# A change to a kernel

A Trainium2 kernel in raw Bass. Each change is traced through the code before it is run; then its result is given, and at the end why.

## The inputs

From the reference program:

~~~python
kernel_name = 'mk_prb_d2_jaxref_r4_2d12f4'
~~~

The reference program's inputs, by name, type and shape:

~~~text
L0_attn_x: float32 [1, 2048, 512]
L0_attn_Wqkv: float32 [512, 1536]
L0_attn_bqkv: float32 [1536]
L0_attn_Wo: float32 [512, 512]
L0_attn_bo: float32 [512]
L0_ffn_Wg: float32 [2, 512]
L0_ffn_W0a: float32 [1024, 512]
L0_ffn_b0a: float32 [1024]
L0_ffn_W0b: float32 [512, 1024]
L0_ffn_b0b: float32 [512]
L0_ffn_W1a: float32 [1024, 512]
L0_ffn_b1a: float32 [1024]
L0_ffn_W1b: float32 [512, 1024]
L0_ffn_b1b: float32 [512]
L1_attn_log_decay: float32 [16]
L1_attn_Wq: float32 [512, 512]
L1_attn_Wk: float32 [512, 512]
L1_attn_Wv: float32 [512, 512]
L1_attn_Wo: float32 [512, 512]
L1_attn_Wg1: float32 [512, 32]
L1_attn_Wg2: float32 [32, 512]
L1_attn_norm_w: float32 [512]
L1_ffn_w1: float32 [1408, 512]
L1_ffn_w2: float32 [1408, 512]
L1_ffn_w3: float32 [512, 1408]
~~~

## The kernel

This version passes the check below. Parts that the changes do not touch are left out, as marked.

~~~python
from contextlib import ExitStack
import numpy as np
import concourse.bass as bass
from concourse import mybir
F32 = mybir.dt.float32
F32R = mybir.dt.float32r
BF16 = mybir.dt.bfloat16
U32, I32 = mybir.dt.uint32, mybir.dt.int32
ALU = mybir.AluOpType
ACT = mybir.ActivationFunctionType
AX = mybir.AxisListType
P = 128
T = 2048
D = 512
KT = D // P
CH = 512
NCH = T // CH
NH = 16
HD = D // NH
HPG = P // HD
TT = CH // P
QT = T // P
NT = QT + 1
FH = 1024
FT = FH // P
GH = 1408
# ... lines 27 to 32 stand in the diff
    def __enter__(self):
        return self
    def __exit__(self, *a):
        self.stack.__exit__(*a)
        self.nc.clear_and_free_semaphores(self.sems)
        self.nc.all_engine_barrier()
    def sb(self, name, shape, dt=F32):
        return self.stack.enter_context(self.nc.sbuf_tensor(f"{self.name}_{name}", shape, dt))
    def ps(self, name, shape):
        return self.stack.enter_context(self.nc.psum_tensor(f"{self.name}_{name}", shape, F32))
    def sem(self, name):
        self.sems.append(self.nc.alloc_semaphore(f"{self.name}_{name}"))
        return self.sems[-1]
    def block(self):
        return self.stack.enter_context(self.nc.Block())
class Chain:
    def __init__(self, eng, sem, base):
        self.eng, self.sem, self.base, self.n = eng, sem, base, 0
    def link(self, ins):
# ... lines 52 to 59 left out
        for par in range(2):
# ... lines 61 to 69 left out
class WeightSplit:
    def __init__(self, st, width, pieces, depth=4, stage=None):
        if stage is None:
            stage = [st.sb(f"wstage{i}", [P, width])[:] for i in range(depth)]
        self.pieces, self.stage, self.depth = pieces, stage, len(stage)
        self.loaded = [st.sem(f"w_loaded{i}") for i in range(self.depth)]
        self.hi_done = st.sem("w_hi_done")
        self.lo_done = st.sem("w_lo_done")
# ... lines 78 to 102 left out
class Quantizer:
    WIDTH = GH // 2
    PIECES = D * GH // P // WIDTH
    def __init__(self, st, weights):
        self.weights = weights
        self.raw = [st.sb(f"q_raw{i}", [P, self.WIDTH]) for i in range(2)]
        self.below, self.above = st.sb("q_below", [P, self.WIDTH]), st.sb("q_above", [P, self.WIDTH])
        self.out = st.sb("q_out", [P, self.WIDTH], F32R)
        self.total, self.thr = st.sb("q_total", [P, P]), st.sb("q_thr", [P, 2])
        self.loaded = [st.sem(f"q_loaded{i}") for i in range(2)]
        self.summed, self.moved, self.thr_set = st.sem("q_summed"), st.sem("q_moved"), st.sem("q_thr_set")
        self.cut, self.made, self.stored = st.sem("q_cut"), st.sem("q_made"), st.sem("q_stored")
    def run(self, pool):
        pieces = [0, 0]
        adds = [0]
        def step(ins):
            ins.then_inc(self.summed, 1)
            adds[0] += 1
            pool.wait_ge(self.summed, adds[0])
# ... lines 122 to 135 left out
        for j, (w_d, q_d, sums_d) in enumerate(self.weights):
# ... lines 137 to 163 left out
            for k in range(self.PIECES):
                n = j * self.PIECES + k
                pool.wait_ge(self.loaded[k % 2], pieces[k % 2] * 16)
                if n:
                    pool.wait_ge(self.made, n)
# ... lines 169 to 175 left out
                pool.tensor_tensor(self.out[:], self.above[:], self.below[:], ALU.subtract).then_inc(self.made, 1)
                pool.wait_ge(self.made, n + 1)
# ... lines 178 to 190 left out
    chain.link(dve.scalar_tensor_tensor(out=tmp, in0=var, scalar=eps, in1=tmp, op0=ALU.add, op1=ALU.mult))
    chain.link(dve.tensor_scalar(tmp, tmp, -0.5, 1.5, ALU.mult, ALU.add))
    chain.link(dve.tensor_tensor(out, out, tmp, ALU.mult))
class TokenNorm:
    LINKS = 5
    def __init__(self, st, x, xh, xl, ident, turned_out, eps, raw=None):
        self.raw = x if raw is None else raw
        self.x, self.xh, self.xl, self.ident, self.out, self.eps = x, xh, xl, ident, turned_out, eps
        self.halves = st.sb("ln_halves", [P, TT, 6])
        self.mv = [st.sb(f"ln_mv{i}", [P, TT, 2]) for i in range(2)]
        self.root, self.inv, self.tmp = (st.sb(n, [P, TT]) for n in ("ln_root", "ln_inv", "ln_tmp"))
        self.halved, self.counted = st.sem("ln_halved"), st.sem("ln_counted")
        self.root_ready, self.newton = st.sem("ln_root_ready"), st.sem("ln_newton")
        self.normed, self.turned = st.sem("ln_normed"), st.sem("ln_turned")
        self.xh_ready, self.xl_ready = st.sem("ln_xh_ready"), st.sem("ln_xl_ready")
# ... lines 206 to 229 left out
    def turn(self, pe, c):
        if c:
            pe.wait_ge(self.xl_ready, c * KT)
        for t in range(TT):
            pe.wait_ge(self.normed, c * TT + t + 1)
            for k in range(KT):
                ins = pe.transpose(self.out[:, k, t * P:(t + 1) * P], self.x[c % 2][:, t, k * P:(k + 1) * P], self.ident)
# ... lines 237 to 240 left out
        act.activation(self.xh[c % 2][:, k, :], self.out[:, k, :], ACT.Copy).then_inc(self.xh_ready, 1)
    def low(self, dve, c, k):
        dve.wait_ge(self.xh_ready, c * KT + k + 1)
        dve.tensor_tensor(self.xl[c % 2][:, k, :], self.out[:, k, :], self.xh[c % 2][:, k, :].bitcast(F32),
                          ALU.subtract).then_inc(self.xl_ready, 1)
class Early:
# ... lines 247 to 253 stand in the diff
def load_queries(eng, q, p, t, qh_d, ql_d, aq_d, arrived):
    rows = slice(p * 2 * HD, (p + 1) * 2 * HD)
    for b, q_d in enumerate((qh_d, ql_d, qh_d)):
        eng.dma_start(q[b * HD:(b + 1) * HD, :, t].bitcast(F32),
                      q_d[rows, t].rearrange("(h f) t -> f h t", h=2)).then_inc(arrived, 16)
    eng.dma_start(q[QROWS:SROWS, :, t].bitcast(F32),
                  aq_d[p * 8:p * 8 + 8, t].rearrange("(h r) t -> r h t", h=2)).then_inc(arrived, 16)
def load_keys(eng, k, p, t, kh_d, kl_d, ak_d, arrived):
    rows = slice(p * 2 * HD, (p + 1) * 2 * HD)
    for b, k_d in enumerate((kh_d, kh_d, kl_d)):
        eng.dma_start(k[b * HD:(b + 1) * HD, :, t].bitcast(F32),
                      k_d[rows, t].rearrange("(h f) t -> f h t", h=2)).then_inc(arrived, 16)
# ... lines 266 to 268 left out
def normed_qkv_stage(nc, early, w_d, bqk_d, bv_d, x_d, cst_d, wg_d, diff, xn_d, qh_d, ql_d, kh_d, kl_d, v_d, alibi):
    NQK, NP = 2 * KT, 2 * KT + TT
    STATS_AT, ROOT_AT, NORM_AT, GATES_AT, TURN_AT, HIGH_AT, LOW_AT = 0, 1, 2, 4, 5, 6, 7
    with Stage(nc, "qkv") as st:
# ... lines 273 to 276 left out
        ident, eps = early.cst[:, 0, :], st.sb("eps", [P, 1])
# ... lines 278 to 280 left out
        wg, product = st.sb("wg", [P, 2, D]), st.sb("product", [P, D])
# ... lines 282 to 292 left out
        made, taken = st.sem("made"), st.sem("taken")
# ... lines 294 to 299 left out
        block = st.block()
        @block.sync
        def _(sp):
# ... lines 303 to 310 left out
            sp.dma_start(early.cst[:], cst_d).then_inc(ident_in, 16)
# ... lines 312 to 339 left out
        def _(pe):
            pe.wait_ge(ident_in, 16)
            norm.turn(pe, 0)
            for c in range(NCH):
                pe.wait_ge(norm.xl_ready, (c + 1) * KT)
                for m in range(NP):
# ... lines 346 to 360 left out
                    last.then_inc(made, 1)
# ... lines 362 to 364 left out
        def _(act):
            def xn_high(c):
                if c >= 2:
                    act.wait_ge(made, (c - 1) * NP)
# ... lines 369 to 393 left out
        def _(dve):
# ... lines 395 to 402 left out
            def gates(c):
                for t in range(TT):
# ... lines 405 to 408 left out
                    dve.tensor_tensor_reduce(out=product[:], in0=x[c % 2][:, t, :], in1=wg[:, 0, :], scale=1.0, scalar=0.0,
                                             op0=ALU.mult, op1=ALU.add, accum_out=diff[:, n:n + 1]).then_inc(gated, 1)
            dve.memset(eps[:], LN_EPS).then_inc(eps_set, 1)
            norm.stats(dve, 0, first_tile)
            norm.normalize(dve, 0)
# ... lines 414 to 420 stand in the diff
            dve.wait_ge(wg_ready, 1)
            gates(0)
            dve.wait_ge(b_in, 32)
            for c in range(NCH):
                for m in range(NP):
                    dve.wait_ge(made, c * NP + m + 1)
                    if m < NQK:
# ... lines 428 to 430 left out
                        dve.tensor_scalar(full[:, m % 4, :], acc[:, m % 4, :], bqk[:, m:m + 1],
                                          float(HD) ** -0.5 if m < KT else 1.0,
# ... lines 433 to 451 left out
        @block.gpsimd
        def _(pool):
            ws.lo_all(pool)
            for j, (src, dst) in enumerate(alibi):
                rows = rounded[0:src.shape[0], :]
                pool.dma_start(rows.bitcast(F32), src).then_inc(al_in, 16)
                pool.wait_ge(al_in, 16 * j + 16)
                pool.tensor_copy(rows, rows.bitcast(F32)).then_inc(al_rounded, 1)
                pool.wait_ge(al_rounded, j + 1)
                pool.dma_start(dst, rows.bitcast(F32)).then_inc(al_stored, 16)
                pool.wait_ge(al_stored, 16 * j + 16)
QROWS, SROWS, KROWS = 3 * HD, 3 * HD + 4, 3 * HD + 6
MAIN = [(c, kt) for c in range(NCH) for kt in range(TT * (c + 1))]
UNITS = [(t, g) for t in range(QT) for g in range(t // TT + 1)]
# ... lines 466 to 473 stand in the diff
def unit_span(t, g):
# ... lines 475 to 487 stand in the diff
        self.idx, self.take = st.sb("idx", [P, NT], U32), st.sb("take", [P, NT], U32)
        self.f0, self.f1, self.expert = st.sb("f0", [P, NT]), st.sb("f1", [P, NT]), st.sb("expert", [P, NT], I32)
class Router:
    PAD, PARTS = 16, 5
    def __init__(self, st, rt, room, cst_d, ids_d, dump_d, idx_d, out):
        self.rt, self.cst_d, self.ids_d, self.dump_d, self.idx_d, self.out = rt, cst_d, ids_d, dump_d, idx_d, out
        cst, work = room
        self.cst = cst[:, 0:2 * P + NT + QT]
        self.tri, self.ones = cst[:, 0:P], cst[:, P:2 * P]
        self.starts, self.token = cst[:, 2 * P:2 * P + NT], cst[:, 2 * P + NT:2 * P + NT + QT]
        n = self.PARTS * (self.PAD + QT)
        self.counts_all = work[:, 0:n]
        self.counts = work[:, 0:n].rearrange("p (a b) -> p a b", a=self.PARTS)
        self.rank, self.place = work[:, n:n + NT], work[:, n + NT:n + NT + QT]
        self.base = work[:, n + 2 * NT:n + 2 * NT + 1]
        self.ids, self.pos = st.sb("ids", [P, QT], U32), st.sb("pos", [P, QT], U32)
        self.cst_in, self.ids_in = st.sem("route_cst_in"), st.sem("route_ids_in")
        self.cleared, self.counted = st.sem("route_cleared"), st.sem("route_counted")
        self.ranked, self.rank_taken = st.sem("route_ranked"), st.sem("route_rank_taken")
        self.step, self.placed = st.sem("route_step"), st.sem("route_placed")
        self.filled, self.scattered, self.idx_in = st.sem("route_filled"), st.sem("route_scattered"), st.sem("route_idx_in")
    def load(self, eng):
        eng.dma_start(self.cst, self.cst_d).then_inc(self.cst_in, 16)
# ... lines 511 to 530 left out
    def places(self, dve):
        rt, first = self.rt, self.counts[:, 0, self.PAD:]
        dve.wait_ge(self.ranked, 1)
        dve.tensor_copy(self.rank, self.out[:, 0:NT]).then_inc(self.rank_taken, 1)
        dve.wait_ge(self.rank_taken, 1)
        rank = self.rank[:, 0:QT]
        chain = Chain(dve, self.step, 0)
        chain.link(dve.tensor_scalar(rt.f0[:], self.starts, self.rank[:, QT:NT], None, ALU.is_lt))
        chain.link(dve.tensor_scalar(rt.f1[:], rt.f0[:], -1.0, 1.0, ALU.mult, ALU.add))
        chain.link(dve.tensor_copy(rt.expert[:], rt.f1[:]))
        chain.link(dve.tensor_reduce(self.base, rt.f0[:], AX.X, ALU.add))
        chain.link(dve.tensor_scalar(self.base, self.base, float(P), None, ALU.mult))
        chain.link(dve.tensor_tensor(self.place, self.token, rank, ALU.subtract))
        chain.link(dve.tensor_scalar(self.place, self.place, self.base, None, ALU.add))
        chain.link(dve.tensor_tensor(rank, rank, self.place, ALU.subtract))
        chain.link(dve.tensor_scalar(rank, rank, -1.0, None, ALU.add))
        chain.link(dve.tensor_tensor(rank, rank, first, ALU.mult))
        chain.link(dve.tensor_tensor(self.place, self.place, rank, ALU.add))
        dve.tensor_copy(self.pos[:], self.place).then_inc(self.placed, 1)
    def store(self, pool):
        by_place = self.idx_d.rearrange("(j p) a -> p (j a)", p=P)
        pool.wait_ge(self.ids_in, 16)
        pool.dma_start(self.idx_d, self.dump_d).then_inc(self.filled, 16)
        pool.wait_ge(self.filled, 16)
        pool.wait_ge(self.placed, 1)
        for t in range(QT):
            pool.indirect_dma_start(self.idx_d, bass.IndirectOffsetOnAxis(ap=self.pos[:, t:t + 1], axis=0),
                                    self.ids[:, t:t + 1], None).then_inc(self.scattered, 16)
        pool.wait_ge(self.scattered, QT * 16)
        pool.dma_start(self.rt.idx[:], by_place, allow_slow_non_contiguous=True).then_inc(self.idx_in, 16)
# ... lines 561 to 567 stand in the diff
        maxes = st.sb("maxes", [P, 2, QT, NCH])
        negmax = st.sb("negmax", [P, 2, TT])
        turned = st.sb("turned", [P, P])
# ... lines 571 to 585 stand in the diff
        SPLIT_FROM, SPLIT_EVERY = 25, 3
        NG, NN = NPAIR * NS, NPAIR * NCH
        ws = WeightSplit(st, FH, ahead, 2)
        quantizer = Quantizer(st, ternary)
# ... lines 590 to 595 stand in the diff
        @block.sync
        def _(sp):
            def queries(p, t):
                load_queries(sp, qs[p % 2], p, t, qh_d, ql_d, aq_d, pair_in[p % 2])
            def keys(p, t):
                load_keys(sp, ks[p % 2], p, t, kh_d, kl_d, ak_d, pair_in[p % 2])
            first, late, whole = slice(0, T - CH), slice(T - CH, T), slice(0, T)
            def store(p, c):
                n = p * NCH + c
                sp.wait_ge(copied, n + 1)
                for h in range(2):
                    o, s = (HD, 0) if h == 0 else (2 * HD, 3 * HD)
                    sp.dma_start(att_d[(p * 2 + h) * HD:(p * 2 + h + 1) * HD, c * CH:(c + 1) * CH],
# ... lines 609 to 674 stand in the diff
                    pe.wait_ge(copied, n - 1)
                for h in range(2):
                    last = pe.matmul(outp[v_cols(h), c % 2, off:CH], vs[p % 2][:, kt, v_cols(h)],
                                     probs[:, g % 4, h, off:CH], start=kt == 0, stop=kt == TT * (c + 1) - 1,
                                     skip_group_check=True)
                last.then_inc(summed, 1)
# ... lines 681 to 707 stand in the diff
                n = p * NCH + c
                act.wait_ge(summed, p * NS + CHUNK_END[c])
# ... lines 710 to 750 stand in the diff
            copy_out(NPAIR - 1, NCH - 1)
            for i in range(2):
# ... lines 753 to 767 stand in the diff
                else:
                    dve.wait_ge(max_step, n * MAX_LINKS + link)
                if link == 1:
                    ins = dve.tensor_copy(split[:, 0].bitcast(F32R), negmax[:])
                if link == 2:
                    ins = dve.tensor_tensor(split[:, 1].bitcast(F32R), negmax[:], split[:, 0], ALU.subtract)
                if link == 3:
                    if n >= 2:
                        dve.wait_ge(rows_stored[n % 2], n // 2 * 64)
                    dve.transpose(rows[n % 2][:].rearrange("p t q -> p (t q)"), turned[:]).then_inc(rows_ready, 1)
                else:
# ... lines 779 to 793 stand in the diff
            for i in range(2):
                pool.memset(vs[i][:].rearrange("p t (a b) -> p t a b", b=HD)[:, :, 0:4:3, :], 1.0).then_inc(ones_set, 1)
            pool.wait_ge(exped, 1)
            router.store(pool)
            for j in range(len(ahead)):
                ws.load(pool, j)
                if j:
                    ws.lo(pool, j - 1)
            ws.lo(pool, len(ahead) - 1)
# ... lines 803 to 809 stand in the diff
    pos = np.arange(T, dtype=np.float32)
    one = np.ones(T, np.float32)
    q = np.stack([np.stack([-pos, hi[h] * one, -pos, lo[h] * one]) for h in range(NH)])
    k = np.stack([np.stack([hi[h] * one, pos, lo[h] * one, pos, one, one]) for h in range(NH)])
    return cst, q.reshape(NH * 4, T), k.reshape(NH * 6, T)
class ExpertWeights:
    def __init__(self, st, early, up_d, down_d, wo_d):
        self.wah, self.wbh = early.wah, early.wbh
        self.wal, self.wbl = (st.sb(n, [P, 2, KT * FH], F32R) for n in ("wal", "wbl"))
        self.woh, self.wol = st.sb("woh", [P, KT, D], F32R), st.sb("wol", [P, KT, D], F32R)
        def pieces(e):
            up = [(up_d[e][k * P:(k + 1) * P, :], slice(k * FH, (k + 1) * FH)) for k in range(KT)]
            down = [(down_d[e][f * P:(f + 1) * P, :], slice(f * D, (f + 1) * D)) for f in range(FT)]
            return ([(d, self.wah[:, e, s], self.wal[:, e, s]) for d, s in up]
                    + [(d, self.wbh[:, e, s], self.wbl[:, e, s]) for d, s in down])
        self.first, self.second = pieces(0), pieces(1)
        self.first += [(wo_d[k * P:(k + 1) * P, :], self.woh[:, k, :], self.wol[:, k, :]) for k in range(KT)]
def gather(pool, out, rows_d, rt, j):
    return pool.indirect_dma_start(out, None, rows_d, bass.IndirectOffsetOnAxis(ap=rt.take[:, j:j + 1], axis=0))
def projection_stage(nc, w, rt, xg, spread_d, xn_d, x_d, att_d, sum_d, out_d):
    HC = CH // 2
# ... lines 831 to 833 left out
    with Stage(nc, "proj") as st:
        at = [st.sb(f"at{i}", [P, KT, HC]) for i in range(2)]
# ... lines 836 to 845 left out
        made, added, stored = st.sem("made"), st.sem("added"), [st.sem(f"stored{i}") for i in range(2)]
        clamped, gathered = st.sem("clamped"), st.sem("gathered")
        block = st.block()
# ... lines 849 to 854 left out
        def _(sp):
            def load_att(n):
                if n >= 2:
                    sp.wait_ge(lo_ready, 2 * (n - 1))
                sp.dma_start(at[n % 2][:], feat(att_d)[:, :, n * HC:(n + 1) * HC]).then_inc(at_in[n % 2], 16)
# ... lines 860 to 880 left out
        def _(pe):
# ... lines 882 to 894 left out
            for n in range(NHC):
                for t in range(PER):
# ... lines 897 to 905 left out
                    last.then_inc(made, 1)
# ... lines 907 to 911 left out
        def _(act):
# ... lines 913 to 917 left out
            for n in range(NHC):
                if n >= 2:
                    act.wait_ge(made, (n - 1) * PER)
                for i, ks in enumerate(HALVES):
                    act.wait_ge(scaled, 2 * n + i + 1)
                    act.activation(ath[n % 2][:, ks, :], at[n % 2][:, ks, :], ACT.Copy).then_inc(hi_ready, 1)
# ... lines 924 to 928 left out
        def _(dve):
            def scale(n):
                dve.wait_ge(at_in[n % 2], (n // 2 + 1) * 16)
                for i, ks in enumerate(HALVES):
                    dve.wait_ge(widened, 2 * n + i + 1)
                    dve.tensor_tensor(at[n % 2][:, ks, :], at[n % 2][:, ks, :], wide[n % 2][:, ks, :], ALU.mult).then_inc(scaled, 1)
# ... lines 935 to 940 left out
            dve.tensor_scalar(rt.take[:], rt.idx[:], float(T - 1), None, ALU.min).then_inc(clamped, 1)
# ... lines 942 to 946 left out
            for n in range(NHC):
# ... lines 948 to 951 left out
                for t in range(PER):
                    i = n * PER + t
                    dve.wait_ge(made, i + 1)
                    dve.tensor_tensor(y[:, i % 4, :], y[:, i % 4, :], acc[:, i % 4, :], ALU.add).then_inc(added, 1)
        @block.gpsimd
        def _(pool):
# ... lines 958 to 965 left out
def experts_stage(nc, w, rt, xg, ident, ba_d, bb_d, bo_d, xn_d, x1a_d, x1_d):
    HT = FT // 2
    with Stage(nc, "moe") as st:
# ... lines 969 to 984 left out
        block = st.block()
        @block.sync
        def _(sp):
# ... lines 988 to 990 left out
        def _(pe):
# ... lines 992 to 1052 left out
        def _(act):
# ... lines 1054 to 1081 left out
        def _(dve):
# ... lines 1083 to 1142 left out
        def _(pool):
# ... lines 1144 to 1186 left out
def glu_stage(nc, w1_d, w2_d, w3_d, xh_d, xl_d, resid_d, out_d):
    LOAD = 3
    with Stage(nc, "glu") as st:
# ... lines 1190 to 1206 left out
        block = st.block()
        LEAD = 2 * GT
# ... lines 1209 to 1215 left out
        def _(sp):
            load_weights(sp, 0)
            for r, par, c in chunk_loop(sp):
                sp.wait_ge(downed, c * GT + GT)
                sp.dma_start(xh[par][:].bitcast(F32), tok(feat(xh_d), c)).then_inc(x_in[par], 16)
                sp.dma_start(xl[par][:].bitcast(F32), tok(feat(xl_d), c)).then_inc(x_in[par], 16)
# ... lines 1222 to 1224 left out
        def _(pe):
            pe.sem_inc(downed, LEAD)
            for r, par, c in chunk_loop(pe):
# ... lines 1228 to 1246 left out
                pe.wait_ge(x_in[par], r * 32 + 32)
# ... lines 1248 to 1255 left out
        def _(act):
# ... lines 1257 to 1259 left out
            for r, par, c in chunk_loop(act):
                def high(f):
                    n = par * GT + f
                    act.wait_ge(hid_ready, c * GT + f + 3)
                    act.wait_ge(downed, c * GT + f - 1 + LEAD)
# ... lines 1265 to 1272 left out
        def _(dve):
# ... lines 1274 to 1277 left out
            for r, par, c in chunk_loop(dve):
# ... lines 1279 to 1291 left out
                dve.wait_ge(downed, c * GT + GT + LEAD)
# ... lines 1293 to 1296 left out
        def _(pool):
# ... lines 1298 to 1304 left out
BANKS = 2
class Ring:
    READER = {"q": "act", "k": "act", "v": "act", "gk": "act", "norm": "dve", "turn": "dve", "out": "dve"}
    def __init__(self):
        order = []
        for c in range(-1, NCH + 1):
            for kind, count, late in (("q", KT, 0), ("k", KT, 0), ("v", TT, 0), ("gk", 1, 0),
                                      ("norm", TT, -1), ("out", TT, 1), ("turn", KT, 0)):
                if 0 <= c - late < NCH:
                    order += [(kind, c - late, n) for n in range(count)]
        self.order = order
        self.at = {product: i for i, product in enumerate(order)}
    def made(self, kind, c, n=0):
        return self.at[kind, c, n] + 1
    def taken(self, kind, c, n=0):
        e = self.READER[kind]
        return e, sum(self.READER[p[0]] == e for p in self.order[:self.at[kind, c, n] + 1])
    def freed(self, kind, c, n=0):
        i = self.at[kind, c, n] - BANKS
        return self.order[i] if i >= 0 else None
def lightning_stage(nc, cst_d, w_d, wg1_d, wg2_d, decay_p_d, decay_f_d, norm_w_d, x_d, zh_d, zl_d, out_d):
    with Stage(nc, "lin") as st:
        NC = 4 * P + HD + KT * P + P + 1
        cst = st.sb("cst", [P, NC])
        at = np.cumsum([0, P, P, P, P, HD, KT * P, P, 1])
        dist, causal, cpos, diag, msel, spread, ident, kpos = (cst[:, a:b] for a, b in zip(at[:-1], at[1:]))
# ... lines 1331 to 1343 left out
        kt_, kd = st.sb("kt", [P, KT, CH]), st.sb("kd", [P, KT, TT, P])
# ... lines 1345 to 1354 left out
        order = ("q", "k", "v", "g1", "o")
# ... lines 1356 to 1361 left out
        ring, upd, o = st.ps("ring", [P, BANKS, CH]), st.ps("upd", [P, CH]), st.ps("o", [P, CH])
        wide = st.ps("wide", [P, HPG, CH])
        mean_sq = upd
        s_in, zeroed, expd, masked = st.sem("s_in"), st.sem("zeroed"), st.sem("expd"), st.sem("masked")
        g2_in = st.sem("g2_in")
        scored, score_taken = st.sem("scored"), st.sem("score_taken")
# ... lines 1368 to 1371 left out
        made, taken = st.sem("made"), {e: st.sem(f"taken_{e}") for e in ("act", "dve")}
# ... lines 1373 to 1378 left out
        block = st.block()
        LINKS = 5
        rg = Ring()
        def bank(kind, c, n=0):
            return ring[:, rg.at[kind, c, n] % BANKS, :]
        def wait_taken(eng, kind, c, n=0):
            e, count = rg.taken(kind, c, n)
            eng.wait_ge(taken[e], count)
        def arrived(eng, kind, c, n=0):
            eng.wait_ge(made, rg.made(kind, c, n))
            return bank(kind, c, n)
        @block.sync
        def _(sp):
# ... lines 1392 to 1419 left out
        def _(pe):
            def slot(kind, c, n=0):
                freed = rg.freed(kind, c, n)
                if freed:
                    wait_taken(pe, *freed)
                return bank(kind, c, n)
            def projected(kind, c, n, w, x_first=False):
# ... lines 1427 to 1433 left out
                last.then_inc(made, 1)
            def norm_turn(c):
                for t in range(TT):
# ... lines 1437 to 1440 left out
                    last.then_inc(made, 1)
# ... lines 1442 to 1448 left out
            def spread_inverses(c):
                pe.wait_ge(newton, (c + 1) * LINKS)
                pe.wait_ge(score_taken, (c + 1) * NI)
                for g in range(KT):
                    rows = slice(g * HD, (g + 1) * HD)
                    last = pe.matmul(wide[:, g, :], spread[rows, g * P:(g + 1) * P], inv[rows, :], start=True, stop=True)
                last.then_inc(spread_made, 1)
            def output(c):
# ... lines 1457 to 1459 left out
                for t in range(TT):
# ... lines 1461 to 1464 left out
                    last.then_inc(made, 1)
            def gates(c):
# ... lines 1467 to 1470 left out
                for g in range(KT):
                    rows = slice(g * HD, (g + 1) * HD)
                    last = pe.matmul(wide[:, g, :], g2[rows, :], gk[rows, :], start=True, stop=True)
                last.then_inc(gate_made, 1)
            def scores(c, t):
# ... lines 1476 to 1482 left out
                for g in range(KT):
                    for h in range(HPG):
                        rows = slice(h * HD, (h + 1) * HD)
                        last = pe.matmul(wide[:, h, g * P:(g + 1) * P], kt_[rows, g, s], qt[rows, g, s],
                                         start=True, stop=True)
                last.then_inc(scored, 1)
# ... lines 1489 to 1524 left out
            for c in range(NCH):
# ... lines 1526 to 1547 left out
                last.then_inc(made, 1)
# ... lines 1549 to 1553 left out
                for g in range(KT):
# ... lines 1555 to 1558 left out
                    last.then_inc(made, 1)
# ... lines 1560 to 1569 left out
        def _(act):
            def take(dst, fn, kind, c, n=0):
                act.activation(dst, arrived(act, kind, c, n), fn).then_inc(taken["act"], 1)
# ... lines 1573 to 1578 left out
            def high(c):
                if c:
                    act.wait_ge(made, rg.made("out", c - 1, TT - 1))
# ... lines 1582 to 1589 left out
            def norm_high(c):
                if c:
                    act.wait_ge(z_stored, c * 32)
                for t in range(TT):
                    rows = arrived(act, "norm", c, t).rearrange("p (k n) -> p k n", n=P)
                    act.activation(xh[:, :, t * P:(t + 1) * P], rows, ACT.Copy).then_inc(norm.xh_ready, 1)
            act.wait_ge(s_in, 4 * 16)
            for h in range(NH):
# ... lines 1598 to 1600 left out
                act.activation(pair_decay[:, h, :], dist, ACT.Exp, scale=ld_f[:, h:h + 1]).then_inc(expd, 1)
            for g in range(KT):
                act.activation(q_decay[:, g, :], cpos, ACT.Exp, scale=ld_p[:, g:g + 1]).then_inc(expd, 1)
            act.activation(k_decay16[:], ld_f[:], ACT.Exp, scale=kpos).then_inc(expd, 1)
            act.activation(c_decay[:], ld_p[:], ACT.Exp, scale=float(P)).then_inc(expd, 1)
# ... lines 1606 to 1608 left out
            for c in range(NCH):
                if c:
                    square(c - 1)
                    act.wait_ge(scored, c * TT)
# ... lines 1613 to 1649 left out
        def _(dve):
# ... lines 1651 to 1681 left out
            def decay(c, t, g):
                n = (c * TT + t) * KT + g
                dve.wait_ge(scored, c * TT + t + 1)
# ... lines 1685 to 1707 left out
            for g in range(KT):
                s = slice(g * HPG, (g + 1) * HPG)
                dve.tensor_tensor(pair_decay[:, s, :], pair_decay[:, s, :],
                                  causal.rearrange("p (a c) -> p a c", a=1).to_broadcast([P, HPG, P]),
                                  ALU.mult).then_inc(masked, 1)
            dve.tensor_copy(k_decay[:].rearrange("p (h d) -> p h d", d=HD),
                            k_decay16[:].rearrange("p (h a) -> p h a", a=1).to_broadcast([P, NH, HD])).then_inc(masked, 1)
# ... lines 1715 to 1749 left out
        def _(pool):
# ... lines 1751 to 1772 left out
    return np.concatenate([np.asarray(a, np.float32) for a in parts], axis=1)
def build(nc, i, out):
# ... lines 1775 to 1784 left out
    with Stage(nc, "route") as st:
        rt, early = Route(st), Early(st)
# ... lines 1787 to 1799 left out
def routing_constants():
    p, c = np.arange(P)[:, None], np.arange(P)[None, :]
    token = np.arange(QT)[None, :] * P + p
    cst = np.concatenate([p <= c, np.ones((P, P)), np.broadcast_to(np.arange(NT) * P, (P, NT)), token], axis=1)
# ... lines 1804 to 1841 left out
~~~

## The check

Each version is built for the chip and then run in the instruction-level simulator with its race detector on. The run must end, and the outputs must be finite and agree with the reference within bounds. A version can fail by a data race, a semaphore race, a deadlock, NaN or inf, wrong values, a read of memory that it has not written, or a refusal by the build. The simulator fills memory that was never written with NaN and refuses most reads of bytes that still belong to an earlier tile. The race detector takes semaphore waits and drains, with what follows from them, as order. Queue order serves between TensorE's matmuls and transposes, except in the row-tile case below; on another engine it does not order a compute instruction's write after an earlier compute instruction's read, whatever the distance. It also counts as data races, when nothing orders them, two engines on one PSUM bank and 32-partition quadrant, reads included; two matmuls from different row tiles of one tiling mode into one bank and quadrant; and two Pool instructions in which different Q7 cores both read or both write the same 16 partitions, the cores being counted from each operand's start partition. A wait on an engine's compute instruction covers its earlier compute instructions. Most reads of SBUF or PSUM bytes last written under another tensor's name are refused, padding included.

## Change 1, to the kernel above

~~~diff
--- before.py
+++ after.py
@@ -27,6 +27,7 @@
 GT = GH // P
 LN_EPS = 1e-5
 NEG = -1e30
+KEEP = 3e38
 class Stage:
     def __init__(self, nc, name):
         self.nc, self.name, self.stack, self.sems = nc, name, ExitStack(), []
@@ -247,7 +248,7 @@
     def __init__(self, st):
         self.wah, self.wbh = st.sb("wah", [P, 2, KT * FH], F32R), st.sb("wbh", [P, 2, KT * FH], F32R)
         self.cst = st.sb("cst", [P, 3, P])
-        self.ident, self.neg_q, self.neg_k = (st.sb(n, [P, P], BF16) for n in ("ident", "neg_q", "neg_k"))
+        self.ident, self.neg_q = (st.sb(n, [P, P], BF16) for n in ("ident", "neg_q"))
     @staticmethod
     def operands(t):
         return t[0:KROWS, 1, :].rearrange("p (h t) -> p h t", h=2)
@@ -414,7 +415,7 @@
             for k in range(KT):
                 norm.low(dve, 0, k)
             dve.wait_ge(ident_in, 16)
-            for i, t in enumerate((early.ident, early.neg_q, early.neg_k)):
+            for i, t in enumerate((early.ident, early.neg_q)):
                 dve.tensor_copy(t[:], early.cst[:, i, :]).then_inc(bf_ready, 1)
             dve.wait_ge(wg_in, 16)
             dve.tensor_tensor(wg[:, 0, :], wg[:, 0, :], wg[:, 1, :], ALU.subtract).then_inc(wg_ready, 1)
@@ -466,8 +467,9 @@
 NS = len(MAIN)
 NPAIR = NH // 2
 CHUNK_END = [sum(TT * (b + 1) for b in range(c + 1)) for c in range(NCH)]
-LEAD, FIRST_LEAD = 28, 20
-MAX_LAG, STORE_LAG, FETCH_LAG, FETCH_BEFORE = 2, 2, 8, 3
+LEAD, FIRST_LEAD = 28, 16
+MAX_LAG, STORE_LAG, FETCH_LAG, FETCH_BEFORE = 1, 2, 8, 3
+SLOTS, SUM_LAG, COPY_AT = 3, 2, 2
 def main_span(c, kt):
     off = max(kt - TT * c, 0) * P
     return off, min(off, CH - 2 * P)
@@ -475,13 +477,28 @@
     width = CH if g < t // TT else (t % TT + 1) * P
     return width, max(width, 2 * P)
 def units_ahead(g):
-    return min(FIRST_LEAD + 3 * (g // 2), g + LEAD, NPAIR * NS)
+    return min(FIRST_LEAD + 3 * g // 2, g + LEAD, NPAIR * NS)
 def step_of_unit(v):
-    return -1 if v < FIRST_LEAD else next(g for g in range(0, NPAIR * NS, 2) if units_ahead(g + 2) > v)
+    return -1 if v < FIRST_LEAD else next(g for g in range(NPAIR * NS) if units_ahead(g + 1) > v)
 def first_step_of(n):
     return n // NCH * NS + (CHUNK_END[n % NCH - 1] if n % NCH else 0)
 def last_unit_of(n):
     return n // NCH * NS + CHUNK_END[n % NCH] - 1
+def on_diagonal(g):
+    c, kt = MAIN[g % NS]
+    return kt >= TT * c
+class ScoreRing:
+    def __init__(self):
+        self.order = [("unit", v) for v in range(FIRST_LEAD)]
+        for g in range(NPAIR * NS):
+            self.order.append(("score", g))
+            self.order += [("unit", v) for v in range(units_ahead(g), units_ahead(g + 1))]
+        self.at = {product: i for i, product in enumerate(self.order)}
+    def slot(self, kind, n):
+        return self.at[kind, n] % SLOTS
+    def freed(self, kind, n):
+        i = self.at[kind, n] - SLOTS
+        return self.order[i] if i >= 0 else None
 class Route:
     def __init__(self, st):
         self.diff = st.sb("diff", [P, QT])
@@ -561,7 +578,7 @@
         pool.wait_ge(self.idx_in, 16)
 def attention_stage(nc, early, aq_d, ak_d, qh_d, ql_d, kh_d, kl_d, v_d, rows_d, att_d, sum_d, rt, route_d, w, ahead, ternary):
     with Stage(nc, "att") as st:
-        cst, ident, neg_q, neg_k = early.cst, early.ident, early.neg_q, early.neg_k
+        ident, neg_q, keep = early.ident, early.neg_q, early.cst[:, 2, :]
         qs, ks = ([Early.operands(t) for t in pair] for pair in ((w.wah, w.wal), (w.wbh, w.wbl)))
         vs = [st.sb(f"vs{i}", [P, QT, 4 * HD]) for i in range(2)]
         probs = st.sb("probs", [P, 4, 2, CH])
@@ -571,15 +588,15 @@
         split = turned[:].rearrange("p (t a h) -> p a h t", t=TT, h=2)[:, 0:2]
         rows = [st.sb(f"rows{i}", [P, TT, HD]) for i in range(2)]
         att = st.sb("att", [P, 2, CH])
-        scores = st.ps("scores", [P, 2, 2, CH])
-        unit = st.ps("unit", [P, 2, CH])
+        ring = st.ps("ring", [P, SLOTS, 2, CH])
+        rg = ScoreRing()
         outp = st.ps("outp", [P, 2, CH])
         turned_set, ones_set = st.sem("turned_set"), st.sem("ones_set")
         pair_in = [st.sem(f"pair_in{i}") for i in range(2)]
         v_in, row_in, rows_stored = ([st.sem(f"{n}{i}") for i in range(2)] for n in ("v_in", "row_in", "rows_stored"))
         unit_made, unit_taken = st.sem("unit_made"), st.sem("unit_taken")
         max_step, rows_ready = st.sem("max_step"), st.sem("rows_ready")
-        scored, exped, summed = st.sem("scored"), st.sem("exped"), st.sem("summed")
+        scored, exped, masked, summed = st.sem("scored"), st.sem("exped"), st.sem("masked"), st.sem("summed")
         copied, stored = st.sem("copied"), [st.sem(f"stored{i}") for i in range(2)]
         block = st.block()
         MAX_LINKS = 3
@@ -590,6 +607,13 @@
         router = Router(st, rt, quantizer.raw, *route_d, outp[:, 1, :])
         def v_cols(h):
             return slice(h * 2 * HD, (h + 1) * 2 * HD)
+        def stored_at(n):
+            made = step_of_unit(min(last_unit_of(n) + MAX_LAG, NG - 1))
+            return made + STORE_LAG if made >= 0 else -1
+        def fetched_at(n):
+            return min(stored_at(n) + FETCH_LAG, first_step_of(n) - FETCH_BEFORE) if stored_at(n) >= 0 else -1
+        def masks_until(g):
+            return sum(on_diagonal(i) for i in range(g + 1))
         def load_values(eng, p):
             eng.dma_start(vs[p % 2][:, :, HD:3 * HD], v_d[:, p * 2 * HD:(p + 1) * 2 * HD].rearrange(
                 "(t p) d -> p t d", p=P)).then_inc(v_in[p % 2], 16)
@@ -609,66 +633,80 @@
                                  att[o:o + HD, c % 2, :]).then_inc(stored[c % 2], 16)
                     sp.dma_start(sum_d[p * 2 + h:p * 2 + h + 1, c * CH:(c + 1) * CH], att[s:s + 1, c % 2, :]
                                  ).then_inc(stored[c % 2], 16)
+            def store_rows(n):
+                sp.wait_ge(rows_ready, n + 1)
+                for r in range(2 * 2):
+                    sp.dma_start(rows_d[n, r, :].rearrange("(t b q) -> b t q", t=TT, q=HD), rows[n % 2][r:P:HD, :, :]
+                                 ).then_inc(rows_stored[n % 2], 16)
+            def store_due(g):
+                for n in range(NN):
+                    if stored_at(n) == g:
+                        store_rows(n)
+            store_due(-1)
             queries(1, first)
             queries(1, late)
             keys(1, whole)
             load_values(sp, 1)
-            for p in range(NPAIR):
-                if p:
-                    store(p - 1, NCH - 1)
-                    if p + 1 < NPAIR:
-                        sp.wait_ge(summed, p * NS)
-                        queries(p + 1, late)
-                        keys(p + 1, whole)
-                        load_values(sp, p + 1)
-                store(p, 0)
-                store(p, 1)
-                if p + 2 < NPAIR:
+            for g in range(NG):
+                p, (c, kt) = g // NS, MAIN[g % NS]
+                store_due(g)
+                if kt == COPY_AT and g > COPY_AT:
+                    store(*divmod(p * NCH + c - 1, NCH))
+                if p and g % NS == COPY_AT and p + 1 < NPAIR:
+                    sp.wait_ge(summed, p * NS)
+                    queries(p + 1, late)
+                    keys(p + 1, whole)
+                    load_values(sp, p + 1)
+                if g % NS == NS - QT and p + 2 < NPAIR:
                     sp.wait_ge(scored, p * NS + NS - QT)
                     queries(p + 2, first)
-                store(p, 2)
             store(NPAIR - 1, NCH - 1)
         @block.tensor
         def _(pe):
-            def unit_product(v, h):
+            def slot(kind, n):
+                before = rg.freed(kind, n)
+                if before and before[0] == "unit":
+                    pe.wait_ge(unit_taken, before[1] + 1)
+                if before and before[0] == "score":
+                    pe.wait_ge(exped, before[1] + 1)
+                return ring[:, rg.slot(kind, n)]
+            def unit_product(v):
                 p, (t, g) = v // NS, UNITS[v % NS]
                 par = p % 2
                 width, cover = unit_span(t, g)
-                if p and v % NS == 0 and h == 0:
+                if p and v % NS == 0:
                     pe.wait_ge(pair_in[par], (p + 1) // 2 * 3 * LOADS * 16)
-                if v:
-                    pe.wait_ge(unit_taken, 2 * v + h - 1)
+                out = slot("unit", v)
                 diag = g == t // TT
-                last = pe.matmul(unit[:, h, 0:cover], qs[par][0:SROWS, h, t * P:(t + 1) * P],
-                                 ks[par][0:SROWS, h, g * CH:g * CH + cover], start=True, stop=not diag)
+                for h in range(2):
+                    last = pe.matmul(out[:, h, 0:cover], qs[par][0:SROWS, h, t * P:(t + 1) * P],
+                                     ks[par][0:SROWS, h, g * CH:g * CH + cover], start=True, stop=not diag)
                 if diag:
-                    last = pe.matmul(unit[:, h, width - P:width], ident[:], neg_q[:], start=False, stop=True)
+                    for h in range(2):
+                        last = pe.matmul(out[:, h, width - P:width], ident[:], neg_q[:], start=False, stop=True)
                 last.then_inc(unit_made, 1)
             def score(g):
                 p, (c, kt) = g // NS, MAIN[g % NS]
                 par, n = p % 2, p * NCH + c
-                off, start = main_span(c, kt)
+                _, start = main_span(c, kt)
                 if kt == 0:
                     pe.wait_ge(row_in[n % 2], (n // 2 + 1) * 16)
                 if g % NS == 0:
                     pe.wait_ge(v_in[par], (p // 2 + 1) * 16)
                 if g == 0:
                     pe.wait_ge(ones_set, 2)
-                if g >= 2:
-                    pe.wait_ge(exped, g - 1)
+                out = slot("score", g)
                 for h in range(2):
-                    diag = kt >= TT * c
-                    last = pe.matmul(scores[:, g % 2, h, start:CH], ks[par][:, h, kt * P:(kt + 1) * P],
-                                     qs[par][:, h, c * CH + start:(c + 1) * CH], start=True, stop=not diag)
-                    if diag:
-                        last = pe.matmul(scores[:, g % 2, h, off:off + P], ident[:], neg_k[:],
-                                         start=False, stop=True)
+                    last = pe.matmul(out[:, h, start:CH], ks[par][:, h, kt * P:(kt + 1) * P],
+                                     qs[par][:, h, c * CH + start:(c + 1) * CH], start=True, stop=True)
                 last.then_inc(scored, 1)
             def sums(g):
                 p, (c, kt) = g // NS, MAIN[g % NS]
                 n = p * NCH + c
                 off, _ = main_span(c, kt)
                 pe.wait_ge(exped, g + 1)
+                if on_diagonal(g):
+                    pe.wait_ge(masked, masks_until(g))
                 if kt == 0 and n == 1:
                     pe.wait_ge(router.rank_taken, 1)
                 if kt == 0 and n >= 2:
@@ -681,27 +719,15 @@
             for v in range(FIRST_LEAD):
                 if v == TT:
                     router.ranks(pe)
-                for h in range(2):
-                    unit_product(v, h)
-            for g in range(0, NG, 2):
-                units = range(units_ahead(g), units_ahead(g + 2))
-                if units:
-                    unit_product(units[0], 0)
+                unit_product(v)
+            for g in range(NG):
                 score(g)
-                if units:
-                    unit_product(units[0], 1)
-                score(g + 1)
-                if units:
-                    unit_product(units[1], 0)
-                    unit_product(units[1], 1)
-                if g:
-                    sums(g - 2)
-                    sums(g - 1)
-                for v in units[2:]:
-                    unit_product(v, 0)
-                    unit_product(v, 1)
-            sums(NG - 2)
-            sums(NG - 1)
+                for v in range(units_ahead(g), units_ahead(g + 1)):
+                    unit_product(v)
+                if g >= SUM_LAG:
+                    sums(g - SUM_LAG)
+            for g in range(NG - SUM_LAG, NG):
+                sums(g)
         @block.scalar
         def _(act):
             def copy_out(p, c):
@@ -710,41 +736,28 @@
                 if n >= 2:
                     act.wait_ge(stored[c % 2], n // 2 * 64)
                 act.activation(att[:, c % 2, :], outp[:, c % 2, :], ACT.Copy).then_inc(copied, 1)
-            def store_rows(n):
-                act.wait_ge(rows_ready, n + 1)
-                for r in range(2 * 2):
-                    act.dma_start(rows_d[n, r, :].rearrange("(t b q) -> b t q", t=TT, q=HD), rows[n % 2][r:P:HD, :, :]
-                                  ).then_inc(rows_stored[n % 2], 16)
             def fetch_rows(n):
                 p, c = divmod(n, NCH)
                 act.wait_ge(rows_stored[n % 2], (n // 2 + 1) * 64)
                 act.dma_start(qs[p % 2][SROWS:SROWS + 2, :, c * CH:(c + 1) * CH].bitcast(F32),
                               rows_d[n].rearrange("(a h) q -> a h q", h=2)).then_inc(row_in[n % 2], 16)
-            def stored_at(n):
-                made = step_of_unit(min(last_unit_of(n) + MAX_LAG, NG - 1))
-                return made + STORE_LAG if made >= 0 else -1
-            def fetched_at(n):
-                return min(stored_at(n) + FETCH_LAG, first_step_of(n) - FETCH_BEFORE) if stored_at(n) >= 0 else -1
-            def move_rows(g):
-                for n in range(NN):
-                    if stored_at(n) == g:
-                        store_rows(n)
+            def fetch_due(g):
                 for n in range(NN):
                     if fetched_at(n) == g:
                         fetch_rows(n)
             router.load(act)
             load_values(act, 0)
-            move_rows(-1)
+            fetch_due(-1)
             for g in range(NG):
                 p, (c, kt) = g // NS, MAIN[g % NS]
                 off, _ = main_span(c, kt)
                 act.wait_ge(scored, g + 1)
                 if g >= 4:
                     act.wait_ge(summed, g - 3)
-                act.activation(probs[:, g % 4, :, off:CH], scores[:, g % 2, :, off:CH], ACT.Exp).then_inc(exped, 1)
-                if kt == 2 and g > 2:
-                    copy_out((g - 3) // NS, MAIN[(g - 3) % NS][0])
-                move_rows(g)
+                act.activation(probs[:, g % 4, :, off:CH], ring[:, rg.slot("score", g), :, off:CH], ACT.Exp).then_inc(exped, 1)
+                if kt == COPY_AT and g > COPY_AT:
+                    copy_out(*divmod(p * NCH + c - 1, NCH))
+                fetch_due(g)
                 piece, between = divmod(g - SPLIT_FROM, SPLIT_EVERY)
                 if g >= SPLIT_FROM and not between and piece < len(ahead):
                     ws.hi(act, piece)
@@ -753,15 +766,22 @@
                 act.wait_ge(stored[i], NN // 2 * 64)
         @block.vector
         def _(dve):
-            def take(v, h):
+            def take(v):
                 t, g = UNITS[v % NS]
                 width, _ = unit_span(t, g)
-                dve.wait_ge(unit_made, 2 * v + h + 1)
-                dve.tensor_reduce(maxes[:, h, t, g:g + 1], unit[:, h, 0:width], AX.X, ALU.max).then_inc(unit_taken, 1)
+                dve.wait_ge(unit_made, v + 1)
+                dve.tensor_reduce(maxes[:, :, t, g:g + 1], ring[:, rg.slot("unit", v), :, 0:width], AX.X, ALU.max
+                                  ).then_inc(unit_taken, 1)
+            def mask(g):
+                off, _ = main_span(*MAIN[g % NS])
+                block = probs[:, g % 4, :, off:off + P]
+                dve.wait_ge(exped, g + 1)
+                dve.tensor_tensor(block, block, keep.rearrange("p (a c) -> p a c", a=1).to_broadcast([P, 2, P]), ALU.min
+                                  ).then_inc(masked, 1)
             def finish_max(n, link):
                 c = n % NCH
                 if link == 0:
-                    dve.wait_ge(unit_taken, 2 * (last_unit_of(n) + 1))
+                    dve.wait_ge(unit_taken, last_unit_of(n) + 1)
                     if n:
                         dve.wait_ge(rows_ready, n)
                     ins = dve.tensor_reduce(negmax[:], maxes[:, :, c * TT:(c + 1) * TT, 0:c + 1], AX.X, ALU.max, negate=True)
@@ -779,15 +799,27 @@
                     ins.then_inc(max_step, 1)
             router.count(dve)
             dve.wait_ge(turned_set, 1)
-            link_at = {2 * last_unit_of(n) + 2 + link: (n, link) for n in range(NN) for link in range(MAX_LINKS + 1)}
-            for v in range(NG + 2):
-                if v == FIRST_LEAD:
-                    router.places(dve)
-                for h in range(2):
-                    if v < NG:
-                        take(v, h)
-                    if 2 * v + h in link_at:
-                        finish_max(*link_at[2 * v + h])
+            first_links = {last_unit_of(n): n for n in range(NN)}
+            pending = []
+            for kind, n in rg.order:
+                if kind == "unit":
+                    if n == FIRST_LEAD:
+                        router.places(dve)
+                    take(n)
+                    if n - 1 in first_links:
+                        finish_max(first_links[n - 1], 2)
+                        finish_max(first_links[n - 1], 3)
+                    if n in first_links:
+                        finish_max(first_links[n], 0)
+                        finish_max(first_links[n], 1)
+                for g in pending:
+                    mask(g)
+                pending = [n] if kind == "score" and on_diagonal(n) else []
+                if (kind, n) == ("unit", NG - 1):
+                    finish_max(NN - 1, 2)
+                    finish_max(NN - 1, 3)
+            for g in pending:
+                mask(g)
         @block.gpsimd
         def _(pool):
             pool.memset(turned[:], 0.0).then_inc(turned_set, 1)
@@ -803,7 +835,7 @@
             quantizer.run(pool)
 def attention_constants():
     i, j = np.arange(P)[:, None], np.arange(P)[None, :]
-    cst = np.stack([np.eye(P), np.where(j > i, NEG, 0.0), np.where(i > j, NEG, 0.0)], axis=1).astype(np.float32)
+    cst = np.stack([np.eye(P), np.where(j > i, NEG, 0.0), np.where(i > j, 0.0, KEEP)], axis=1).astype(np.float32)
     slope = np.float32([1.0 / 2 ** (h / 2) for h in range(NH)])
     hi = (slope.view(np.uint32) & np.uint32(0xFFFFF000)).view(np.float32)
     lo = slope - hi
~~~

### Trace

1. Hunks in order.
- `KEEP = 3e38` is added. The bf16 tile `neg_k` and its copy go, so `bf_ready` gets two increments instead of three.
- `FIRST_LEAD` becomes 16, `MAX_LAG` 1, and `units_ahead` and `step_of_unit` work per step. `on_diagonal` and `ScoreRing` are new.
- `keep` is `early.cst[:, 2, :]`. PSUM `scores` and `unit` become `ring`. Semaphore `masked` is new.
- SP takes over `store_rows`. PE, ACT and DVE loops are rewritten around the ring.
- DVE gains `mask(g)`, an in-place min on `probs`. The third constant becomes 0 or KEEP.

2. PSUM space. `ring` is 3 x 2 x 512 x 4 = 12288 bytes, six banks. `outp` is 4096 bytes, two banks. The sum is 16384 bytes, exactly the partition, and each `[.., h, :]` is one bank. SBUF shrinks by `neg_k`.

3. Does the schedule name every unit once? `units_ahead(0)` = min(16, 28) = 16 = FIRST_LEAD, `units_ahead(1)` = 17, `units_ahead(2)` = 19. At g = 24 both bounds are 52, and later the lead is 28. `units_ahead(320)` = 320. The function never falls, so the ranges tile 0..319, and `step_of_unit(319)` is 291. PE issues in the same sequence as `rg.order`.

4. Can a ring slot be rewritten too soon? Entry i waits for entry i-3: `unit_taken >= v+1` for a unit, `exped >= g+1` for a score. Entry 3 (unit 3) waits for `unit_taken` 1. Entry 16 is score 0 in slot 1 and waits for unit 13. Entry 17, unit 16, waits for unit 14. Entry 19, unit 17, has slot 1 and waits for score 0 through `exped` 1. PE therefore never meets a reader in its banks, and a DVE read and a later ACT read of one bank are ordered through PE. This closes.

5. Accumulation in `unit_product`: h = 0 and h = 1 each start a group in their own bank, then `ident`/`neg_q` adds to each with `start=False`. The Trainium skill's PSUM page says a first matmul clears bits over its whole bank, and only its bank. The two open groups are in different banks, so neither is cleared.

6. Operands. `take` reduces `[P, 2, width]` over X into `[P, 2, 1]`, the elements agreeing. The two-head reads stay inside one slot, and width never exceeds the written `cover`. The old exp read both banks in one access too. In `mask`, both inputs are fp32 `[P, 2, P]` in SBUF starting at partition 0. The same broadcast form stands at `causal...to_broadcast`. `early.cst` index 2 is written by `sp.dma_start(early.cst[:], cst_d)` in the earlier stage, under that name.

7. Is the mask ordered with exp and sums? `mask(g)` waits `exped >= g+1`. `sums(g)` waits `masked >= masks_until(g)`. Exp of g+4 on the same `probs` slot waits `summed >= g+1`. For g = 0..3 the counts are 1..4. For g = 4..7 of chunk 1 no mask is made, and g = 8 needs 5. Each masked block is `off:off+P`, the only columns of the used span where a key can exceed its query. The constant zeros i > j, key above query, as the old `neg_k` did.

8. Can DVE starve PE? `mask(g)` follows the next entry's work. After score 0 comes unit 16, which PE issues in step 0, while `sums(0)` comes in step 2. At the tail there are only scores: entry g+1 releases `mask(g)` with no wait on PE, and a last loop covers 319. No cycle here.

9. `router.places` runs before `take(16)`. PE does `ranks` at v = 4, and waits `rank_taken` only in `sums(4)`, step 6. Unit 16 is entry 17, so DVE arrives independently. This closes.

10. Row maxima. For n = 0, links 0 and 1 follow unit 3, links 2 and 3 unit 4. `stored_at(0)` and `stored_at(1)` (unit 12) are -1, so SP stores both before its loop and ACT fetches both. For n = 2, unit 24 appears at step 5, the store is at 7 and the fetch at 9, before score 12. For n = 3: 16, 18, 21, before 24. The last unit triggers links 0 and 1, then links 2 and 3 explicitly. Later `take` writes on `maxes` follow DVE's own wait on `max_step`, which covers the earlier read.

11. Does SP block itself? At g = 6, `store` waits `copied >= 1`. ACT copies in step 6 after `summed >= 4`, made by PE in step 5. Link 3 of n = 5 occurs at step 24 and needs rows 3, stored at 18. Link 3 of n = 9 occurs at 64 and needs rows 7, stored at 54. Pair 2 loads at SP step 42, and its units begin at PE step 52. For same-parity `row_in`, n = 6 is fetched at 46 after score 40 waited for n = 4. These all go forward.

12. Are loads overwriting live operands? `queries(2, first)` waits `scored >= 24`, after units 0..39 and the first three chunks. Late queries, keys and values wait `summed >= p*NS`, the other pair's last use. This holds.

13. Exponent of unmasked scores. ALiBi gives slope times (key - query), up to 127 in the first head, and the causal maximum does not bound future keys. fp32 exp overflows near 88.7, so `probs` can hold +inf briefly. `ALU.min` with 0 turns it into 0, with no product inf x 0, before `sums` reads it. No NaN arises. An instruction-level finiteness test would object to this value. Whether the simulator tests each write for finiteness is not shown, and the outputs remain finite.

14. `bf_ready` loses one increment. The printed lines contain no wait on it, and any wait is in omitted lines. The stage barrier orders the two remaining copies for the attention stage.

15. The forecast is a pass. The riskiest new access is the in-place min on `probs`, closed by `pe.wait_ge(masked, masks_until(g))`. The transient infinity of step 13 is the main remaining doubt, with the unseen `bf_ready` consumer second.

Verdict before the run: it passes the check (chance of passing: 60 in 100).

### Result

The version produced NaN or inf.

~~~text
NonfiniteError: dt.float32@att_ring_set+1024:[[3072, 128], [1, 1024]]_acted has 775 nonfinite elements, 0.591278076171875%
~~~

## Trying a fix

Step 13 found it. `att_ring_set+1024` is ring slot 1, where score 0 sits; 775 of its 128 x 1024 exponentials (0.591%) overflow in ACT before `mask` runs. The future keys must be masked before `ACT.Exp`, in PSUM by DVE, which keeps the masking off PE.

~~~diff
--- before.py
+++ after.py
@@ -706,6 +706,4 @@
                 off, _ = main_span(c, kt)
                 pe.wait_ge(exped, g + 1)
-                if on_diagonal(g):
-                    pe.wait_ge(masked, masks_until(g))
                 if kt == 0 and n == 1:
                     pe.wait_ge(router.rank_taken, 1)
@@ -753,4 +751,6 @@
                 off, _ = main_span(c, kt)
                 act.wait_ge(scored, g + 1)
+                if on_diagonal(g):
+                    act.wait_ge(masked, masks_until(g))
                 if g >= 4:
                     act.wait_ge(summed, g - 3)
@@ -775,6 +775,6 @@
             def mask(g):
                 off, _ = main_span(*MAIN[g % NS])
-                block = probs[:, g % 4, :, off:off + P]
-                dve.wait_ge(exped, g + 1)
+                block = ring[:, rg.slot("score", g), :, off:off + P]
+                dve.wait_ge(scored, g + 1)
                 dve.tensor_tensor(block, block, keep.rearrange("p (a c) -> p a c", a=1).to_broadcast([P, 2, P]), ALU.min
                                   ).then_inc(masked, 1)
@@ -836,5 +836,5 @@
 def attention_constants():
     i, j = np.arange(P)[:, None], np.arange(P)[None, :]
-    cst = np.stack([np.eye(P), np.where(j > i, NEG, 0.0), np.where(i > j, 0.0, KEEP)], axis=1).astype(np.float32)
+    cst = np.stack([np.eye(P), np.where(j > i, NEG, 0.0), np.where(i > j, NEG, KEEP)], axis=1).astype(np.float32)
     slope = np.float32([1.0 / 2 ** (h / 2) for h in range(NH)])
     hi = (slope.view(np.uint32) & np.uint32(0xFFFFF000)).view(np.float32)
~~~

Future keys become `NEG` in the ring slot, so their exponentials are zero. `scored`, `masked` and `exped` order PE, DVE, ACT and the slot's next PE write. The new risk is a cycle, since exp now waits on DVE: link 3 of n = 5, in step 24, needs rows stored at step 18, which need ACT only through step 14. Later steps of the attention stage have not yet run, so a hidden second fault remains possible. Chance of passing: 83 in 100.

The patched version passed the check.

The run confirms that masking in the ring before `ACT.Exp` passes; it was not run on a chip. For the check this cures the fault, with DVE still masking. Given up is masking in `probs` while later exponentials run: a diagonal exp now waits on DVE. The forecast's "only through step 14" is false: unit 40 follows score 16, which waits for `exped` 16, so ACT step 15, still before step 24.

## Why change 1 failed

The deciding rule is the check's: NaN or inf fails, and the message shows that it is applied to an intermediate result too. Before the change, the `ident`/`neg_k` matmul added -1e30 to future keys before `ACT.Exp`. By the code, the later min with 0 discards +inf and `sums` waits for it, so a chip should be unharmed (not run).

On a chip. Only the checker objects to this; by the code and the pages no harm to the result on a chip follows (not run).

The trace in hindsight. Step 13 found the event and then left open whether it counts: "Whether the simulator tests each write for finiteness is not shown, and the outputs remain finite." The check lists "NaN or inf" as a failure of its own, beside the demand for finite outputs, and does not confine it to outputs.

It also left the matter as "can hold +inf briefly", without counting. In score 0, head 0 has slope 1 and key - query differences up to 127. Those from 89 up, by ALiBi alone, give 39·40/2 = 780 overflows in the very first exp, on any schedule. Unless the q·k terms are large, overflow is bound to happen, and step 15 should have weighed it as an event that occurs instead of calling it "the main remaining doubt" under a forecast of a pass.

The slot reuse of step 4 and the row schedule of step 10 hold. The `bf_ready` doubt of step 14 was no fault: the patched version passes with two increments.

To carry over. When a causal mask moves from before an exponential to after it, bound the exponent of the masked elements with the real constants. Under a check that counts inf on the way, an overflow there fails even if a later min clears it.
